# A change to a kernel

A Trainium2 kernel in Tile. Each change is traced through the code before it is run; then its result is given, and at the end why.

## The inputs

The reference program's inputs, by name, type and shape:

~~~text
L0_attn_x: float32 [32, 256, 128]
L0_attn_norm_gamma: float32 [128]
L0_attn_norm_beta: float32 [128]
L0_attn_in_w: float32 [128, 768]
L0_attn_in_b: float32 [768]
L0_attn_conv_w: float32 [256, 1, 3]
L0_attn_conv_b: float32 [256]
L0_attn_A_log: float32 [256, 64]
L0_attn_B_p: float32 [256, 64]
L0_attn_C_p: float32 [256, 64]
L0_attn_D_p: float32 [256]
L0_attn_out_w: float32 [256, 128]
L0_attn_out_b: float32 [128]
L0_ffn_gate_w: float32 [16, 128]
L0_ffn_Wg: float32 [16, 256, 128]
L0_ffn_Wu: float32 [16, 256, 128]
L0_ffn_Wd: float32 [16, 128, 256]
L0_ffn_Ws_g: float32 [256, 128]
L0_ffn_Ws_u: float32 [256, 128]
L0_ffn_Ws_d: float32 [128, 256]
L1_attn_qkv_w: float32 [128, 384]
L1_attn_qkv_b: float32 [384]
L1_attn_gate_w: float32 [128, 128]
L1_attn_gate_b: float32 [128]
L1_attn_ln_g: float32 [128]
L1_attn_ln_b: float32 [128]
L1_ffn_gate_w: float32 [128, 8]
L1_ffn_gate_b: float32 [8]
L1_ffn_w1: float32 [8, 128, 512]
L1_ffn_b1: float32 [8, 512]
L1_ffn_w2: float32 [8, 512, 128]
L1_ffn_b2: float32 [8, 128]
L1_ffn_ws1: float32 [128, 512]
L1_ffn_bs1: float32 [512]
L1_ffn_ws2: float32 [512, 128]
L1_ffn_bs2: float32 [128]
L2_attn_W_dq: float32 [128, 32]
L2_attn_W_uq: float32 [32, 128]
L2_attn_W_dkv: float32 [128, 32]
L2_attn_W_uk: float32 [32, 128]
L2_attn_W_uv: float32 [32, 128]
L2_attn_W_o: float32 [128, 128]
L2_ffn_base_W: float32 [128, 128]
L2_ffn_base_b: float32 [128]
L2_ffn_shared_A: float32 [16, 128]
L2_ffn_shared_B: float32 [128, 16]
L2_ffn_routed_A: float32 [6, 16, 128]
L2_ffn_routed_B: float32 [6, 128, 16]
L2_ffn_router_W: float32 [6, 128]
L2_ffn_router_b: float32 [6]
L3_attn_W_in: float32 [128, 128]
L3_attn_b_in: float32 [128]
L3_attn_W_out: float32 [128, 128]
L3_attn_b_out: float32 [128]
L3_attn_decay: float32 []
L3_attn_mix: float32 []
L3_ffn_in_proj_w: float32 [384, 128]
L3_ffn_in_proj_b: float32 [384]
L3_ffn_out_proj_w: float32 [128, 128]
L3_ffn_out_proj_b: float32 [128]
L3_ffn_ln1_g: float32 [128]
L3_ffn_ln1_b: float32 [128]
L3_ffn_ln2_g: float32 [128]
L3_ffn_ln2_b: float32 [128]
L3_ffn_w_group: float32 [128, 4]
L3_ffn_b_group: float32 [4]
L3_ffn_w_expert: float32 [4, 128, 2]
L3_ffn_b_expert: float32 [4, 2]
L3_ffn_w1: float32 [8, 128, 256]
L3_ffn_b1: float32 [8, 256]
L3_ffn_w2: float32 [8, 256, 128]
L3_ffn_b2: float32 [8, 128]
~~~

## The kernel

This version passes the check below. Parts that the changes do not touch are left out, as marked.

~~~python
import itertools
from contextlib import ExitStack
import numpy as np
import concourse.bass as bass
import concourse.tile as tile
from concourse import mybir
from concourse.masks import make_identity
F32 = mybir.dt.float32
BF16 = mybir.dt.bfloat16
F32R = mybir.dt.float32r
AF = mybir.ActivationFunctionType
ALU = mybir.AluOpType
AX = mybir.AxisListType
PSUM = bass.MemoryType.PSUM
DRAM = bass.MemoryType.DRAM
P = 128
NB, SEQ, D = 32, 256, 128
NT = NB * SEQ // P
NBLK = NT // 4
LN_EPS = 1e-5
NEG = -1e30
class Ctx:
    def __init__(self, tc, ins, es):
        self.tc, self.nc, self.ins = tc, tc.nc, ins
        nc = self.nc
        self.cp = es.enter_context(tc.tile_pool(name="persist", bufs=1))
        cp = self.cp
        self.x = cp.tile([P, NT, D], F32, name="x_sb")
        self.ident = cp.tile([P, P], F32, name="ident")
        make_identity(nc, self.ident)
        self.ones = cp.tile([1, P], F32, name="ones_row")
        nc.gpsimd.memset(self.ones, 1.0)
    def pool(self, es, name, bufs=1, space=None):
        kw = {} if space is None else {"space": space}
        return es.enter_context(self.tc.tile_pool(name=name, bufs=bufs, **kw))
    def load(self, pool, name, src=None, shape=None, eng=None):
        src = self.ins[name] if src is None else src
        t = pool.tile(list(shape or src.shape), F32, name=f"w_{name}")
        (eng or self.nc.sync).dma_start(t, src)
        return t
    def load_bcast(self, pool, name, n):
        t = pool.tile([P, n], F32, name=f"b_{name}")
        self.nc.sync.dma_start(t, self.ins[name].partition_broadcast(P))
        return t
    def rsqrt(self, pool, v, tag):
        nc = self.nc
        shape = list(v.shape)
        r = pool.tile(shape, F32, name=f"r_{tag}")
        t = pool.tile(shape, F32, name=f"t_{tag}")
        nc.scalar.activation(t, v, AF.Sqrt)
        nc.vector.reciprocal(r, t)
        nc.vector.tensor_mul(t, r, r)
        nc.vector.tensor_mul(t, t, v)
        nc.vector.tensor_scalar(t, t, -0.5, 1.5, ALU.mult, ALU.add)
        nc.vector.tensor_mul(r, r, t)
        return r
    def ln_stats(self, pool, src, tag, double=False):
        nc = self.nc
        st = pool.tile([P, NT, 6], F32, name=f"st_{tag}")
        for j in range(NT):
            nc.vector.bn_stats(st[:, j, :], src[:, j, :])
        mean = pool.tile([P, NT], F32, name=f"mean_{tag}")
        dif = pool.tile([P, NT], F32, name=f"dif_{tag}")
        m2 = pool.tile([P, NT], F32, name=f"m2_{tag}")
# ... lines 65 to 70 left out
        ve = pool.tile([P, NT], F32, name=f"ve_{tag}")
# ... lines 72 to 75 left out
        v2 = pool.tile([P, NT], F32, name=f"v2_{tag}")
# ... lines 77 to 81 left out
        return mean, r, r2
    def normed(self, out, j, mean, r, src=None):
        src = self.x if src is None else src
        self.nc.vector.tensor_scalar(
            out, src[:, j, :], mean[:, j : j + 1], r[:, j : j + 1], ALU.subtract, ALU.mult
        )
    def transpose4(self, ps, xn):
        for i in range(4):
            self.nc.tensor.transpose(ps[:, i * P : (i + 1) * P], xn[:, i, :], self.ident)
    def block_rows(self, pool, name, n):
        nc = self.nc
        m = pool.tile([P, n], F32, name=name)
        nc.vector.tensor_reduce(
            m, self.ident.rearrange("p (n k) -> p n k", n=n), axis=AX.X, op=ALU.add
        )
        return m
    def softmax(self, pool, out, lg):
        nc = self.nc
        n, k = lg.shape[1:]
        m = pool.tile([P, n], F32, name=f"sm_{n}")
        nc.vector.tensor_reduce(m, lg, axis=AX.X, op=ALU.max)
        nc.vector.tensor_sub(out, lg, m.unsqueeze(2).to_broadcast([P, n, k]))
        nc.scalar.activation(out, out, AF.Exp)
        nc.vector.tensor_reduce(m, out, axis=AX.X, op=ALU.add)
        nc.vector.reciprocal(m, m)
        nc.vector.tensor_mul(out, out, m.unsqueeze(2).to_broadcast([P, n, k]))
    def causal(self, pool, name="tri"):
        nc = self.nc
        m = pool.tile([P, P], F32, name=name)
        nc.gpsimd.memset(m, 1.0)
        nc.gpsimd.affine_select(
            out=m, in_=m, pattern=[[1, P]], compare_op=ALU.is_ge, fill=0.0, base=0,
            channel_multiplier=-1,
        )
        return m
    def top(self, pool, v, count):
        nc = self.nc
        n, k = v.shape[1:]
        beat = pool.tile([P, n, k, k], F32, name=f"beat{k}")
# ... lines 121 to 128 left out
        m = pool.tile([P, n, k], F32, name=f"top{k}")
# ... lines 130 to 132 left out
    def to_channels(self, dst, pp, wk, stats, affine=None):
        nc = self.nc
        for blk in range(NBLK):
            xn = wk.tile([P, 4, D], F32, name="xn")
            for i in range(4):
                self.normed(xn[:, i, :], 4 * blk + i, *stats)
            t = pp.tile([P, 512], F32, name="t")
# ... lines 140 to 146 left out
def l0_attn(K):
    nc, ins = K.nc, K.ins
    DI, NS, KW = 256, 64, 384
    GC = 4
    with ExitStack() as es:
        sp = K.pool(es, "a0", 1)
        wk = K.pool(es, "a0w", 2)
# ... lines 154 to 157 left out
        cols = K.load(sp, "a0_cols")
        gamma, beta = cols[:, 0:1], cols[:, 1:2]
        bias_v, bias_g, d_p = cols[:, 2:4], cols[:, 4:6], cols[:, 6:8]
        hT = sp.tile([P, NB, SEQ + 2], F32, name="hT")
        u = sp.tile([P, DI, 2, NB], F32, name="u")
# ... lines 163 to 165 left out
        kpad = [dram.tile([P, KW], F32, name=f"kpad{c}") for c in range(2)]
# ... lines 167 to 174 left out
        tt = sp.tile([P, SEQ], F32, name="tt")
# ... lines 176 to 179 left out
        kk = sp.tile([P, 2, KW], F32, name="kk")
        nc.gpsimd.memset(kk, 0.0)
        def impulse(c):
            acc = kk[:, c, 0:SEQ]
            for n in range(NS):
                e = kw.tile([P, SEQ], F32, name="e")
                last = nc.scalar.activation(e, tt, AF.Exp, scale=a_t[:, c, n : n + 1])
                nc.vector.scalar_tensor_tensor(
                    acc, e, b_t[:, c, n : n + 1], acc, ALU.mult, ALU.add
                )
            k0 = kk[:, c, SEQ - 1 : SEQ]
            nc.vector.tensor_add(k0, k0, d_p[:, c : c + 1])
            nc.sync.dma_start(kpad[c], kk[:, c, :])
            return last.ins
        exps = impulse(0)
        with ExitStack() as ks:
            kp = K.pool(ks, "a0k", 1)
            cw = kp.tile([P, 3, DI], F32, name="cw")
            nc.sync.dma_start(cw, ins["a0_conv_w"].partition_broadcast(P))
            wc = sp.tile([P, 3, DI], F32, name="wc")
# ... lines 200 to 202 left out
            brow = sp.tile([4, DI], F32, name="brow")
            cwr = kp.tile([4, DI], F32, name="cwr")
            inb = kp.tile([4, DI], F32, name="inb")
# ... lines 206 to 210 left out
            valid = sp.tile([4, SEQ], F32, name="valid")
# ... lines 212 to 217 left out
        with ExitStack() as ps:
# ... lines 219 to 221 left out
            for blk in range(NBLK):
                xn = wk.tile([P, 4, D], F32, name="xn")
                x0 = wk.tile([P, 4, D], F32, name="x0")
# ... lines 225 to 227 left out
                t = pt.tile([P, 512], F32, name="t")
# ... lines 229 to 235 left out
                for b in (2 * blk, 2 * blk + 1):
                    up = pu.tile([P, 2, DI], F32, name="up")
# ... lines 238 to 252 left out
        with ExitStack() as ps:
            tp = K.pool(ps, "a0tp", 4)
            py = K.pool(ps, "a0py", 3, PSUM)
            for g in range(DI // 8):
                yp = py.tile([P, 8, 2 * NB], F32, name="yp")
                for q in range(8 // GC):
                    c0 = g * 8 + q * GC
                    tz = tp.tile([P, GC, SEQ], F32, name="tz")
# ... lines 261 to 278 left out
        with ExitStack() as ps:
# ... lines 280 to 283 left out
            for blk in range(NBLK):
                z = gw.tile([P, 2, 512], F32, name="z")
                rhs = hT[:, 2 * blk : 2 * blk + 2, 1 : SEQ + 1]
                for c in range(2):
                    yT = py.tile([P, 512], F32, name="yT")
# ... lines 289 to 293 left out
                    v = pg.tile([P, 512], F32, name="v")
                    g = pg.tile([P, 512], F32, name="g")
# ... lines 296 to 301 left out
                    sv = gw.tile([P, 512], F32, name="sv")
                    sg = gw.tile([P, 512], F32, name="sg")
# ... lines 304 to 314 left out
                o = po.tile([P, 4, D], F32, name="o")
# ... lines 316 to 326 left out
def l0_ffn(K):
    nc, ins = K.nc, K.ins
    NE, CAP, F = 16, 32, 256
    ES = NE * CAP
    with ExitStack() as es:
        sp = K.pool(es, "f0", 1)
        xn = sp.tile([P, NT, D], F32, name="xn")
        idx = sp.tile([P, 4, CAP], F32, name="idx")
        tab = sp.tile([P, 4, 2, 8, 4], F32, name="tab")
# ... lines 336 to 340 left out
        same_e = sp.tile([P, NE], F32, name="same_e")
# ... lines 342 to 344 left out
        sel_b = sp.tile([P, 8, P], F32, name="sel_b")
# ... lines 346 to 350 left out
        rep = sp.tile([64, 2, 4, CAP], F32, name="rep")
# ... lines 352 to 356 left out
        tok = sp.tile([P, 2], F32, name="tok")
# ... lines 358 to 361 left out
        pos = sp.tile([P, SEQ], F32, name="pos")
# ... lines 363 to 366 left out
        with ExitStack() as ts:
            xp = K.pool(ts, "f0x", 1)
            wk = K.pool(ts, "f0w", 2)
            xnT = xp.tile([P, NBLK, 512], F32, name="xnT")
            sc = xp.tile([P, 2, NB, NE], F32, name="sc")
            with ExitStack() as ps:
                pt = K.pool(ps, "f0pt", 2, PSUM)
                pl = K.pool(ps, "f0pl", 1, PSUM)
                lg = pl.tile([P, 2, NB, NE], F32, name="lg")
                for blk in range(NBLK):
                    for j in range(4 * blk, 4 * blk + 4):
                        K.normed(xn[:, j, :], j, mean, r)
                    t = pt.tile([P, 512], F32, name="t")
# ... lines 380 to 392 left out
            def choose(q):
                t = pt.tile([P, SEQ], F32, name="st")
# ... lines 395 to 399 left out
                s = wk.tile([P, SEQ], F32, name="s")
                nc.vector.tensor_copy(s, t)
                vi = wk.tile([P, 2, CAP], F32, name="vi")
                iu = wk.tile([P, CAP], mybir.dt.uint32, name="iu")
                for k in range(CAP // 8):
# ... lines 405 to 407 left out
                    if k < CAP // 8 - 1:
                        nxt = wk.tile([P, SEQ], F32, name="s")
# ... lines 410 to 413 left out
                vt = pt.tile([64, P], F32, name="vt")
                nc.tensor.transpose(vt, vi.rearrange("p k s -> p (k s)"), K.ident)
                vs = wk.tile([64, P], F32, name="vs")
                nc.vector.tensor_copy(vs, vt)
                o = pt.tile([P, 2, P], F32, name="st")
# ... lines 419 to 423 left out
                own = wk.tile([P, 64, 4], F32, name="own")
# ... lines 425 to 431 left out
            def shared(blk):
                h = wk.tile([P, 2, 512], F32, name="h")
                for c in range(2):
                    g = pg.tile([P, 512], F32, name="g")
                    u = pg.tile([P, 512], F32, name="u")
# ... lines 437 to 441 left out
                o = po.tile([P, 4, D], F32, name="o")
# ... lines 443 to 454 left out
        xs = K.pool(es, "f0s", 1).tile([P, 4, NB, 4, CAP], F32, name="xs")
        ew = K.pool(es, "f0e", 3)
        def expert(e):
            return (
                K.load(ew, "f0_wg", ins["f0_wg"][e]),
                K.load(ew, "f0_wu", ins["f0_wu"][e]),
                K.load(ew, "f0_wd", ins["f0_wd"][e].rearrange("(c p) d -> p c d", p=P), [P, 2, D]),
            )
        experts = [expert(0), expert(1)]
        with ExitStack() as ps:
# ... lines 465 to 467 left out
            for q in range(4):
                bd = gw.tile([P, NE, CAP], F32, name="bd")
# ... lines 470 to 473 left out
                for b8 in range(8):
                    b = 8 * q + b8
                    ib = pi.tile([P, ES], F32, name="ib")
# ... lines 477 to 480 left out
                    xg = px.tile([P, ES], F32, name="xg")
                    for h in range(2):
                        pick = gw.tile([P, ES], F32, name=f"pick{h}")
# ... lines 484 to 493 left out
        with ExitStack() as ps:
# ... lines 495 to 497 left out
            for e in range(NE):
# ... lines 499 to 501 left out
                for hb in range(2):
                    xe = xs[:, e // 4, 16 * hb : 16 * hb + 16, e % 4, :]
                    h = hw.tile([P, 2, 512], F32, name="h")
                    for c in range(2):
                        g = pg.tile([P, 512], F32, name="g")
                        u = pg.tile([P, 512], F32, name="u")
# ... lines 508 to 512 left out
                    o = po.tile([P, 512], F32, name="o")
# ... lines 514 to 516 left out
        with ExitStack() as ps:
# ... lines 518 to 520 left out
            for b in range(NB):
                t = pt.tile([P, 4, D], F32, name="t")
                eo = bw.tile([P, 4, D], F32, name="eo")
                put = bw.tile([P, 4, SEQ], F32, name="put")
# ... lines 525 to 533 left out
                o = po.tile([P, 2, D], F32, name="o")
# ... lines 535 to 542 left out
def l1_attn(K):
    nc, ins = K.nc, K.ins
    with ExitStack() as es:
        sp = K.pool(es, "a1", 1)
        wk = K.pool(es, "a1w", 3)
        w = K.load(sp, "a1_w")
        wq, wkk, wv, wg = (w[:, i * D : (i + 1) * D] for i in range(4))
        bv = K.load(sp, "a1_bv")
        cols = K.load(sp, "a1_cols")
        bq, bk, bg, gamma, beta = (cols[:, i : i + 1] for i in range(5))
        mean, _, r2 = K.ln_stats(sp, K.x, "a1", double=True)
        xnT = sp.tile([P, NBLK, 512], F32, name="xnT")
        kg = sp.tile([P, NBLK, 512], F32, name="kg")
        tri = K.causal(sp)
        mask = sp.tile([P, 3, P], F32, name="mask")
# ... lines 558 to 560 left out
        vs = [sp.tile([P, 4, D + 1], F32, name=f"v{i}") for i in range(2)]
        for v in vs:
            nc.gpsimd.memset(v[:, :, D : D + 1], 1.0)
        with ExitStack() as ps:
# ... lines 565 to 567 left out
            for blk in range(NBLK):
                gp = pk.tile([P, 512], F32, name="gp")
                kp = pk.tile([P, 512], F32, name="kp")
                nc.tensor.matmul(gp, wg, xnT[:, blk, :], start=True, stop=True)
                nc.tensor.matmul(kp, wkk, xnT[:, blk, :], start=True, stop=True)
                sg = wk.tile([P, 512], F32, name="sg")
                nc.scalar.activation(sg, gp, AF.Sigmoid, bias=bg)
                nc.vector.scalar_tensor_tensor(kg[:, blk, :], kp, bk, sg, ALU.add, ALU.mult)
        with ExitStack() as ps:
# ... lines 577 to 580 left out
            for blk in range(NBLK):
                qp = pq.tile([P, 512], F32, name="qp")
                nc.tensor.matmul(qp, wq, xnT[:, blk, :], start=True, stop=True)
                q = wk.tile([P, 512], F32, name="q")
                k = wk.tile([P, 512], F32, name="k")
                qr = wk.tile([P, 512], F32, name="qr")
# ... lines 587 to 594 left out
                vp = pv.tile([P, 4, D], F32, name="vp")
# ... lines 596 to 604 left out
                for b in range(2):
                    c = b * SEQ
                    at = pa.tile([P, 3, P], F32, name="at")
# ... lines 608 to 614 left out
                    a = wk.tile([P, 3, P], F32, name="a")
                    nc.vector.tensor_mul(a, at, mask)
                    o = po.tile([P, 2, D + 1], F32, name="o")
# ... lines 618 to 623 left out
                    den = wk.tile([P, 2], F32, name="den")
# ... lines 625 to 631 left out
def l1_ffn(K):
    nc, ins = K.nc, K.ins
    NE, F = 8, 512
    FC = F // P
    with ExitStack() as es:
        sp = K.pool(es, "f1", 1)
        ew = K.pool(es, "f1e", 2)
        def expert(e):
            return (
                K.load(ew, "f1_w1", ins["f1_w1"][e]),
                K.load(ew, "f1_w2", ins["f1_w2"][e].rearrange("(c p) d -> p c d", p=P), [P, FC, D]),
            )
# ... lines 644 to 649 left out
        xnT = sp.tile([P, NBLK, 512], F32, name="xnT")
        cmb = sp.tile([P, NT, NE + 1], F32, name="cmb")
        cmbT = sp.tile([NE + 1, NBLK, 512], F32, name="cmbT")
        nc.gpsimd.memset(cmb, 1.0)
        with ExitStack() as ps:
# ... lines 655 to 659 left out
            lp = pl.tile([P, NT, NE], F32, name="lp")
# ... lines 661 to 668 left out
            lg = cp.tile([P, NT, NE], F32, name="lg")
            nc.scalar.copy(lg, lp)
            top = K.top(cp, lg, 2)
            m = cp.tile([P, NT], F32, name="m")
# ... lines 673 to 681 left out
            for blk in range(NBLK):
                t = pp.tile([NE + 1, 512], F32, name="ct")
# ... lines 684 to 689 left out
        for e in range(NE + 1):
# ... lines 691 to 693 left out
            for blk in range(NBLK):
                h = hw.tile([P, FC, 512], F32, name="h")
                for c in range(FC):
                    hp = ph.tile([P, 512], F32, name="hp")
# ... lines 698 to 700 left out
                    nc.scalar.activation(
                        h[:, c, :], hp, AF.Gelu, bias=b1[:, e * FC + c : e * FC + c + 1]
                    )
                o = po.tile([P, 4, D], F32, name="o")
                for i in range(4):
                    for c in range(FC):
                        nc.tensor.matmul(
                            o[:, i, :], h[:, c, i * P : (i + 1) * P], w2[:, c, :],
                            start=c == 0, stop=c == FC - 1 and e < NE,
                        )
                    if e == NE:
                        nc.tensor.matmul(
                            o[:, i, :], cmbT[:, blk, i * P : (i + 1) * P], b2,
                            start=False, stop=True,
                        )
                if e == NE:
# ... lines 717 to 725 left out
HEADS, HD = 16, 8
PAIRS = HEADS // 2
ONE = HD
LEAD = 12
RING = 4
TOP = 48
def attention(K, es, tag, rows, wq, wk, wv, qb, kb, bv, wo, bo, dst, causal):
    nc = K.nc
    sp = K.pool(es, tag + "s", 1)
    xp = K.pool(es, tag + "x", 2)
    hp = K.pool(es, tag + "h", 2)
    wp = K.pool(es, tag + "w", 2)
    ep = K.pool(es, tag + "e", 8)
    dp = K.pool(es, tag + "d", 3, DRAM)
    ps = K.pool(es, tag + "ps", 2, PSUM)
# ... lines 741 to 743 left out
    val = [sp.tile([P, 2, HEADS, 32], F32, name=f"val{i}") for i in range(RING)]
# ... lines 745 to 747 left out
    keys = [sp.tile([P, PAIRS, SEQ], F32R, name=f"k{i}") for i in range(RING)]
    qs = [sp.tile([P, PAIRS, SEQ], F32R, name=f"q{i}") for i in range(RING)]
    for k, q in zip(keys, qs):
        nc.gpsimd.memset(k.bitcast(F32), 1.0)
        nc.gpsimd.memset(q.bitcast(F32), 0.0)
    nh = 3 if causal else 4
    used = nh * P
    spans = [(0, P), (P, used)] if causal else [(0, SEQ), (SEQ, used)]
    hide = {}
    if causal:
        eye = sp.tile([P, P], BF16, name="eye")
        nc.vector.tensor_copy(eye, K.ident)
        for name, sign in (("q", 1), ("k", -1)):
            hide[name] = sp.tile([P, 2, P], BF16, name=f"hide{name}")
            nc.gpsimd.memset(hide[name], 0.0)
            nc.gpsimd.affine_select(
                out=hide[name], in_=hide[name], pattern=[[0, 2], [-sign, P]],
                compare_op=ALU.is_ge, fill=NEG, base=0, channel_multiplier=sign,
            )
    def cover(t, name):
        nc.tensor.matmul(
            t.rearrange("p (n q) -> p n q", n=3)[:, 0:3:2, :], eye, hide[name],
            start=False, stop=True,
        )
    xT_of, tops, exps, out_of, on_of, oT_of = {}, {}, {}, {}, {}, {}
    def turn(b):
        x = rows(b)
        t = pm.tile([P, SEQ], F32, name="m")
        for h in range(2):
            nc.tensor.transpose(t[:, h * P : (h + 1) * P], x[:, h, :], K.ident)
        xT_of[b] = xp.tile([P, SEQ], F32, name="xT")
        nc.scalar.copy(xT_of[b], t)
    def project(b):
        t = pm.tile([P, 2, SEQ], F32, name="m")
        for i, w in enumerate((wq, wk)):
            nc.tensor.matmul(t[:, i, :], w, xT_of[b], start=True, stop=True)
        for i, (bias, to) in enumerate(((qb, qs[b % RING]), (kb, keys[b % RING]))):
            half = [hp.tile([P, SEQ], F32R, name=f"half{n}") for n in range(2)]
            hi, lo = half
            if bias is None:
                nc.scalar.copy(hi, t[:, i, :])
                nc.vector.tensor_sub(lo, t[:, i, :], hi.bitcast(F32))
            else:
                nc.scalar.activation(hi, t[:, i, :], AF.Identity, bias=bias)
                nc.vector.scalar_tensor_tensor(
                    lo, t[:, i, :], bias, hi.bitcast(F32), ALU.add, ALU.subtract
                )
            d = dp.tile([2, 2, P, SEQ], F32, name=f"d{i}")
            for n in range(2):
                nc.sync.dma_start(
                    (d[n] if i == 0 else d[:, n]).rearrange("r p s -> p r s"),
                    half[n].bitcast(F32).unsqueeze(1).to_broadcast([P, 2, SEQ]),
                )
            d = d.rearrange("m n (c j p) s -> j (m n c) p s", j=2, p=PAIRS)
            for j in range(2):
                nc.sync.dma_start(to[64 * j : 64 * j + 4 * HD].bitcast(F32), d[j])
    def contents(b):
        xT = xT_of.pop(b)
        t = pm.tile([P, 2, P], F32, name="m")
        if bv is not None:
            nc.tensor.matmul(
                t, K.ones, bv.unsqueeze(1).to_broadcast([1, 2, P]), start=True, stop=False
            )
        for h in range(2):
            nc.tensor.matmul(
                t[:, h, :], xT[:, h * P : (h + 1) * P], wv,
                start=bv is None, stop=bv is None or h == 1,
            )
        nc.scalar.copy(val[b % RING][:, :, :, 0:HD], t.rearrange("p h (n c) -> p h n c", c=HD))
    def highs(b, p, j):
        q, k = qs[b % RING], keys[b % RING]
        if j == 1:
            out_of["s"] = ps.tile([P, 2, 512], F32, name="s")
        s = out_of["s"]
        r = slice(64 * j, 64 * j + TOP)
        for h, (lo, hi) in enumerate(spans):
            nc.tensor.matmul(
                s[:, j, lo:hi], q[r, p, h * P : (h + 1) * P], k[r, p, 0 : hi - lo],
                start=h == 0, stop=not causal and h == 1,
            )
            yield
        if causal:
            cover(s[:, j, 0:used], "q")
        yield
    def maxima(b, p):
        if p == 0:
            tops[b] = wp.tile([P, 3 if causal else 2, 2, PAIRS], F32, name="top")
        n = 3 if causal else 2
        nc.vector.tensor_reduce(
            tops[b][:, :, :, p].rearrange("q h j -> q j h"),
            out_of["s"][:, :, 0:used].rearrange("q j (h k) -> q j h k", h=n), axis=AX.X,
            op=ALU.max, negate=True,
        )
    def lower(b):
        top = tops.pop(b)
        if causal:
            nc.vector.tensor_tensor(top[:, 1], top[:, 1], top[:, 2], ALU.min)
        cut = wp.tile([P, 2, 2, HEADS], F32, name="cut")
        high = wp.tile([P, 2, HEADS], F32R, name="high")
        top = top[:, 0:2].rearrange("q h j p -> q h (j p)")
        nc.vector.tensor_copy(high, top)
        nc.vector.tensor_copy(cut[:, :, 0, :], high.bitcast(F32))
        nc.vector.tensor_sub(cut[:, :, 1, :], top, high.bitcast(F32))
        t = pm.tile([2 * HEADS, 2, P], F32, name="m")
        for h in range(2):
            nc.tensor.transpose(
                t[:, h, :], cut[:, h].rearrange("q i n -> q (i n)"), K.ident
            )
        row = wp.tile([2 * HEADS, SEQ], F32R, name="row")
        nc.vector.tensor_copy(row, t.rearrange("n h q -> n (h q)"))
        for i in range(2):
            for j in range(2):
                r = i * HEADS + j * PAIRS
                at = 64 * j + TOP + i
                nc.sync.dma_start(
                    qs[b % RING][at : at + 1].bitcast(F32), row[r : r + PAIRS].bitcast(F32)
                )
    def weights(b, p, j):
        q, k = qs[b % RING], keys[b % RING]
        r = slice(64 * j, 64 * j + 64)
        t = pt.tile([P, used], F32, name="t")
        for kh in range(2):
            late = kh * P if causal else 0
            nc.tensor.matmul(
                t[:, kh * SEQ : kh * SEQ + SEQ - late], k[r, p, kh * P : (kh + 1) * P],
                q[r, p, late:SEQ], start=kh == 0, stop=not causal and kh == 1,
            )
            yield
        if causal:
            cover(t, "k")
        e = exps[2 * p + j] = ep.tile([P, used], F32, name="e")
        nc.scalar.activation(e, t, AF.Exp)
        yield
    def values(b, g, kh):
        if kh == 0 and g == 0:
            out_of[b] = xp.tile([P, 4, SEQ], F32, name="out")
        if kh == 0 and g % 2 == 0:
            out_of[b, 0] = pa.tile([P, 2, SEQ], F32, name="o")
        o = out_of[b, 0][:, g % 2]
        late = kh * P if causal else 0
        for i in range(4):
            nc.tensor.matmul(
                o[32 * i : 32 * i + 32, late:SEQ], val[b % RING][:, kh, 4 * g + i, :],
                exps[4 * g + i][:, kh * SEQ : kh * SEQ + SEQ - late],
                start=kh == 0, stop=kh == 1, tile_position=(0, 32 * i),
            )
        if kh and g % 2:
            nc.scalar.copy(out_of[b][:, g - 1 : g + 1, :], out_of.pop((b, 0)))
    def heads(b, h):
        t = pm.tile([P, 4, P], F32, name="m")
        for g in range(4):
            nc.tensor.transpose(t[:, g, :], out_of[b][:, g, h * P : (h + 1) * P], K.ident)
        t = t.rearrange("p g (i c) -> p (g i) c", c=32)
        rec = wp.tile([P, HEADS], F32, name="rec")
        on = on_of[b, h] = wp.tile([P, HEADS, HD], F32, name="on")
        nc.vector.reciprocal(rec, t[:, :, ONE])
        nc.vector.tensor_mul(on, t[:, :, 0:HD], rec.unsqueeze(2).to_broadcast([P, HEADS, HD]))
    def back(b, h):
        if h == 0:
            oT_of[b] = wp.tile([P, SEQ], F32, name="oT")
        else:
            out_of.pop(b)
        t = pm.tile([P, P], F32, name="m")
        nc.tensor.transpose(t, on_of.pop((b, h)).rearrange("p n c -> p (n c)"), K.ident)
        nc.scalar.copy(oT_of[b][:, h * P : (h + 1) * P], t)
    def join(b):
        oT = oT_of.pop(b)
        t = pm.tile([P, 2, P], F32, name="m")
        if bo is not None:
            nc.tensor.matmul(
                t, K.ones, bo.unsqueeze(1).to_broadcast([1, 2, P]), start=True, stop=False
            )
        for h in range(2):
            nc.tensor.matmul(
                t[:, h, :], oT[:, h * P : (h + 1) * P], wo,
                start=bo is None, stop=bo is None or h == 1,
            )
        y = dst[:, 2 * b : 2 * b + 2, :]
        nc.vector.tensor_add(y, y, t)
    total = NB * PAIRS
    def step(t):
        b, p = t // PAIRS, t % PAIRS
        now = 0 <= t < total
        a = t + LEAD
        for j in range(2):
            both = [weights(b, p, j)] if now else []
            if a < total:
                both.append(highs(a // PAIRS, a % PAIRS, 1 - j))
            for _ in itertools.zip_longest(*both):
                pass
        if a < total:
            maxima(a // PAIRS, a % PAIRS)
        v = t - 2
        if 0 <= v < total:
            values(v // PAIRS, v % PAIRS // 2, v % 2)
        ahead, known = b + RING - 1, (a - 1) // PAIRS
        fetch = RING <= ahead < NB
        before = 1 <= b <= NB
        if p == 0 and fetch:
            turn(ahead)
        if p == 1 and fetch:
            project(ahead)
        if p == 2 and before:
            heads(b - 1, 0)
        if p == 3 and before:
            back(b - 1, 0)
        if p == 3 and fetch:
            contents(ahead)
        if a % PAIRS == 0 and 0 <= known < NB:
            lower(known)
        if p == 5 and before:
            heads(b - 1, 1)
        if p == 6 and before:
            back(b - 1, 1)
        if p == 7 and before:
            join(b - 1)
    with K.tc.manual_schedule(engines={nc.tensor.engine, nc.scalar.engine, nc.vector.engine}):
        for b in range(RING):
# ... lines 966 to 968 left out
        for t in range(-LEAD, total + PAIRS):
            step(t)
def l2_attn(K):
    nc, ins = K.nc, K.ins
    DC = 32
    with ExitStack() as es:
        sp = K.pool(es, "a2", 1)
        xw = K.pool(es, "a2x", 2)
        wo = K.load(sp, "a2_wo")
        w = sp.tile([P, 3, P], F32, name="wqkv")
        mean, r = K.ln_stats(sp, K.x, "a2")
        with ExitStack() as ps:
            wp = K.pool(ps, "a2w", 1)
            pp = K.pool(ps, "a2p", 1, PSUM)
            up = K.load(wp, "a2_up")
            down = K.load(wp, "a2_down", ins["a2_down"].rearrange("n r d -> r n d"), [DC, 2, D])
            t = pp.tile([P, 3, P], F32, name="t")
            for n, i in ((0, 0), (1, 1), (2, 1)):
                nc.tensor.matmul(
                    t[:, n, :], down[:, i, :], up[:, n * P : (n + 1) * P], start=True, stop=True
                )
            nc.vector.tensor_scalar_mul(w[:, 0, :], t[:, 0, :], HD**-0.5)
            nc.vector.tensor_copy(w[:, 1:3, :], t[:, 1:3, :])
        def rows(b):
            xn = xw.tile([P, 2, D], F32, name="xn")
            for i in range(2):
                j = 2 * b + i
                nc.gpsimd.tensor_scalar(
                    xn[:, i, :], K.x[:, j, :], mean[:, j : j + 1], r[:, j : j + 1],
                    ALU.subtract, ALU.mult,
                )
            return xn
        attention(
            K, es, "a2", rows, w[:, 0, :], w[:, 1, :], w[:, 2, :], None, None, None, wo, None,
            K.x, True,
        )
def l2_ffn(K):
    nc, ins = K.nc, K.ins
    NE, R = 6, 16
    NR = R * (NE + 1)
    with ExitStack() as es:
        sp = K.pool(es, "f2", 1)
        wk = K.pool(es, "f2w", 3)
        base = K.load(sp, "f2_base")
        down = K.load(sp, "f2_down")
        up = K.load(sp, "f2_up")
# ... lines 1015 to 1017 left out
        xnT = sp.tile([P, NBLK, 512], F32, name="xnT")
        gate = sp.tile([P, NT, NE], F32, name="gate")
        with ExitStack() as ps:
# ... lines 1021 to 1023 left out
            lg = pl.tile([P, NT, NE], F32, name="lg")
            nc.tensor.matmul(
                lg, K.ones, rb.unsqueeze(1).to_broadcast([1, NT, NE]), start=True, stop=False
            )
            for j in range(NT):
                nc.tensor.matmul(
                    lg[:, j, :], xnT[:, j // 4, j % 4 * P : (j % 4 + 1) * P], rw,
                    start=False, stop=j == NT - 1,
                )
            K.softmax(sp, gate, lg)
        top = K.top(sp, gate, 2)
        nc.vector.tensor_mul(gate, gate, top)
        den = sp.tile([P, NT], F32, name="den")
        nc.vector.tensor_reduce(den, gate, axis=AX.X, op=ALU.add)
        nc.vector.tensor_scalar_add(den, den, 1e-6)
        nc.vector.reciprocal(den, den)
        nc.vector.tensor_mul(gate, gate, den.unsqueeze(2).to_broadcast([P, NT, NE]))
        hs = [sp.tile([P, 4, NR + 1], F32, name=f"h{i}") for i in range(2)]
        for h in hs:
            nc.gpsimd.memset(h[:, :, NR : NR + 1], 1.0)
        with ExitStack() as ps:
# ... lines 1045 to 1047 left out
            for blk in range(NBLK):
                hp = ph.tile([P, 4, NR], F32, name="hp")
# ... lines 1050 to 1060 left out
                t = pp.tile([NR + 1, 512], F32, name="t")
                for i in range(4):
                    nc.tensor.transpose(t[:, i * P : (i + 1) * P], h[:, i, :], K.ident)
                hT = wk.tile([NR + 1, 512], F32, name="hT")
                nc.scalar.copy(hT, t)
                o = po.tile([P, 4, D], F32, name="o")
# ... lines 1067 to 1072 left out
def l3_attn(K):
    nc, ins = K.nc, K.ins
    with ExitStack() as es:
        sp = K.pool(es, "a3", 1)
        wk = K.pool(es, "a3w", 3)
# ... lines 1078 to 1083 left out
        w_now = sp.tile([P, D], F32, name="w_now")
        w_old = sp.tile([P, D], F32, name="w_old")
        rest = sp.tile([P, 1], F32, name="rest")
# ... lines 1087 to 1089 left out
        decay = sp.tile([P, SEQ], F32, name="decay")
        nc.vector.tensor_copy(decay, dm[:, 0:1].to_broadcast([P, SEQ]))
        xnT = [sp.tile([P, 2, SEQ + 1], F32, name=f"xnT{i}") for i in range(3)]
# ... lines 1093 to 1097 left out
        for blk in range(NBLK):
            xn = wk.tile([P, 4, D], F32, name="xn")
            for i in range(4):
                K.normed(xn[:, i, :], 4 * blk + i, mean, r)
            t = pp.tile([P, 512], F32, name="t")
# ... lines 1103 to 1105 left out
            hp = ph.tile([P, 512], F32, name="hp")
            nc.tensor.matmul(hp, w_now, xt[:, :, 1 : SEQ + 1], start=True, stop=False)
            nc.tensor.matmul(hp, w_old, xt[:, :, 0:SEQ], start=False, stop=True)
            h = wk.tile([P, 2, SEQ], F32, name="h")
            nc.scalar.activation(h.rearrange("p b s -> p (b s)"), hp, AF.Relu, bias=b_in)
            st = wk.tile([P, 2, SEQ], F32, name="st")
# ... lines 1112 to 1115 left out
            o = po.tile([P, 4, D], F32, name="o")
            nc.tensor.matmul(
                o, K.ones, b_out.unsqueeze(1).to_broadcast([1, 4, D]), start=True, stop=False
            )
            for i in range(4):
                nc.tensor.matmul(
                    o[:, i, :], st[:, i // 2, i % 2 * P : (i % 2 + 1) * P], w_out,
                    start=False, stop=i == 3,
                )
            xb = K.x[:, 4 * blk : 4 * blk + 4, :]
            nc.vector.tensor_add(xb, xb, o)
def l3_ffn(K):
    nc, ins = K.nc, K.ins
    NG, NE, F = 4, 8, 256
    FC = F // P
    with ExitStack() as es:
        sp = K.pool(es, "f3", 1)
        y = sp.tile([P, NT, D], F32, name="y")
        def channels(pp):
            for blk in range(NBLK):
                t = pp.tile([P, 512], F32, name="t")
                K.transpose4(t, y[:, 4 * blk : 4 * blk + 4, :])
                nc.scalar.copy(xnT[:, blk, :], t)
        with ExitStack() as ps:
            wp = K.pool(ps, "f3w", 1)
            mean, r = K.ln_stats(wp, K.x, "f3")
            def rows(b):
                for j in (2 * b, 2 * b + 1):
                    nc.gpsimd.tensor_scalar(
                        y[:, j, :], K.x[:, j, :], mean[:, j : j + 1], r[:, j : j + 1],
                        ALU.subtract, ALU.mult,
                    )
                return y[:, 2 * b : 2 * b + 2, :]
            qkv = K.load(wp, "f3_qkv")
            wq, wk, wv = qkv[:, 0:P], qkv[:, P : 2 * P], qkv[:, 2 * P :]
            wo = K.load(wp, "f3_wo")
            cols = K.load(wp, "f3_cols")
            bv, bo = K.load(wp, "f3_bv"), K.load(wp, "f3_bo")
            qb, kb = cols[:, 0:1], cols[:, 1:2]
            nc.vector.tensor_scalar_mul(wq, wq, HD**-0.5)
            nc.vector.tensor_scalar_mul(qb, qb, HD**-0.5)
            attention(K, ps, "f3", rows, wq, wk, wv, qb, kb, bv, wo, bo, y, False)
        sp = K.pool(es, "f3m", 1)
        xnT = sp.tile([P, NBLK, 512], F32, name="xnT")
        ew = K.pool(es, "f3e", 2)
        def expert(e):
            return (
                K.load(ew, "f3_w1", ins["f3_w1"][e]),
                K.load(ew, "f3_w2", ins["f3_w2"][e].rearrange("(c p) d -> p c d", p=P), [P, FC, D]),
            )
# ... lines 1166 to 1171 left out
        def affine(t, i):
            n = t.shape[1]
            nc.gpsimd.tensor_mul(t, t, ln[:, i : i + 1, :].to_broadcast([P, n, D]))
            nc.gpsimd.tensor_add(t, t, ln[:, i + 1 : i + 2, :].to_broadcast([P, n, D]))
        cmb = sp.tile([P, NT, NE], F32, name="cmb")
        with ExitStack() as ps:
# ... lines 1178 to 1187 left out
            bank = pl.tile([P, 2, 512], F32, name="ge")
            ge = bank[:, :, 0 : n * (NG + NE)].rearrange("p h (n e) -> p h n e", n=n)
            for h in range(2):
                nc.tensor.matmul(
                    ge[:, h], K.ones, gate_b.unsqueeze(1).to_broadcast([1, n, NG + NE]),
                    start=True, stop=False,
                )
                for j in range(n):
                    t = h * n + j
                    nc.tensor.matmul(
                        ge[:, h, j, :], xnT[:, t // 4, t % 4 * P : (t % 4 + 1) * P], gate_w,
                        start=False, stop=j == n - 1,
                    )
            lg = gp.tile([P, NT, NG], F32, name="lg")
            le = gp.tile([P, NT, NE], F32, name="le")
# ... lines 1203 to 1216 left out
            for blk in range(NBLK):
                t = pp.tile([NE, 512], F32, name="ct")
                for i in range(4):
                    nc.tensor.transpose(t[:, i * P : (i + 1) * P], cmb[:, 4 * blk + i, :], K.ident)
                cT = cw.tile([NE, 512], F32, name="cT")
                nc.scalar.copy(cT, t)
                o = po.tile([P, 4, D], F32, name="o")
# ... lines 1224 to 1229 left out
        with ExitStack() as ps:
# ... lines 1231 to 1233 left out
            for e in range(NE):
# ... lines 1235 to 1237 left out
                for blk in range(NBLK):
                    h = hw.tile([P, FC, 512], F32, name="h")
                    for c in range(FC):
                        hp = ph.tile([P, 512], F32, name="hp")
# ... lines 1242 to 1247 left out
                    o = po.tile([P, 4, D], F32, name="o")
# ... lines 1249 to 1268 left out
STAGES = [l0_attn, l0_ffn, l1_attn, l1_ffn, l2_attn, l2_ffn, l3_attn, l3_ffn]
def build(tc, ins, out, stages=None):
    with ExitStack() as es:
        K = Ctx(tc, ins, es)
# ... lines 1273 to 1280 left out
        dst = out.rearrange("(j p) d -> p j d", p=P)
# ... lines 1282 to 1285 left out
def layout(i):
    def col(*vs):
        return np.ascontiguousarray(
            np.concatenate([np.asarray(v).reshape(-1, P).T for v in vs], axis=1)
        )
    def row(v):
        return np.asarray(v).reshape(1, -1)
    L = {"x": np.asarray(i["L0_attn_x"]).reshape(NB * SEQ, D)}
# ... lines 1294 to 1297 left out
    L["a0_conv_w"] = a["conv_w"][:, 0, :].T
    L["a0_conv_b"] = row(a["conv_b"])
    L["a0_A"], L["a0_B"], L["a0_C"] = a["A_log"], a["B_p"], a["C_p"]
    L["a0_out_w"], L["a0_out_b"] = a["out_w"], row(a["out_b"])
    a = {k[7:]: np.asarray(v) for k, v in i.items() if k.startswith("L0_ffn_")}
    L["f0_gate_w"] = a["gate_w"].T
# ... lines 1304 to 1307 left out
    L["a1_w"] = np.concatenate([a["qkv_w"], a["gate_w"]], axis=1)
    L["a1_cols"] = col(a["qkv_b"][:256], a["gate_b"], a["ln_g"], a["ln_b"])
    L["a1_bv"] = row(a["qkv_b"][256:])
    a = {k[7:]: np.asarray(v) for k, v in i.items() if k.startswith("L1_ffn_")}
    L["f1_gate_w"], L["f1_gate_b"] = a["gate_w"], row(a["gate_b"])
    L["f1_w1"] = np.concatenate([a["w1"], a["ws1"][None]])
    L["f1_w2"] = np.concatenate([a["w2"], a["ws2"][None]])
    L["f1_b1"] = col(a["b1"], a["bs1"])
    L["f1_b2"] = np.concatenate([a["b2"], row(a["bs2"])])
    def paired(w):
        w = np.asarray(w)
        w = w.reshape(w.shape[0], PAIRS, 2, HD).transpose(0, 3, 2, 1)
        return w.reshape(w.shape[0], HEADS * HD)
    a = {k[8:]: np.asarray(v) for k, v in i.items() if k.startswith("L2_attn_")}
    L["a2_down"] = np.stack([a["W_dq"].T, a["W_dkv"].T])
    L["a2_up"] = np.concatenate([paired(a["W_uq"]), paired(a["W_uk"]), a["W_uv"]], axis=1)
    L["a2_wo"] = a["W_o"]
    a = {k[7:]: np.asarray(v) for k, v in i.items() if k.startswith("L2_ffn_")}
    L["f2_base"] = a["base_W"].T
    L["f2_down"] = np.concatenate([a["shared_A"], a["routed_A"].reshape(-1, D)]).T
    L["f2_up"] = np.concatenate(
        [a["shared_B"].T, a["routed_B"].transpose(0, 2, 1).reshape(-1, D), row(a["base_b"])]
    )
    L["f2_router_w"], L["f2_router_b"] = a["router_W"].T, row(a["router_b"])
    a = {k[8:]: np.asarray(v) for k, v in i.items() if k.startswith("L3_attn_")}
    L["a3_w_in"], L["a3_w_out"] = a["W_in"].T, a["W_out"].T
    L["a3_b_in"], L["a3_b_out"] = col(a["b_in"]), row(a["b_out"])
    L["a3_dm"] = row(np.stack([a["decay"], a["mix"]]))
    a = {k[7:]: np.asarray(v) for k, v in i.items() if k.startswith("L3_ffn_")}
    w, b = a["in_proj_w"].T, row(a["in_proj_b"])
    L["f3_qkv"] = np.concatenate(
        [paired(w[:, :D]), paired(w[:, D : 2 * D]), w[:, 2 * D :]], axis=1
    )
    L["f3_cols"] = col(paired(b[:, :D]), paired(b[:, D : 2 * D]))
    L["f3_bv"], L["f3_wo"], L["f3_bo"] = b[:, 2 * D :], a["out_proj_w"].T, row(a["out_proj_b"])
    L["f3_ln"] = row(np.stack([a["ln1_g"], a["ln1_b"], a["ln2_g"], a["ln2_b"]]))
    L["f3_gate_w"] = np.concatenate(
        [a["w_group"], a["w_expert"].transpose(1, 0, 2).reshape(D, -1)], axis=1
    )
    L["f3_gate_b"] = row(np.concatenate([a["b_group"], a["b_expert"].reshape(-1)]))
    L["f3_w1"], L["f3_b1"] = a["w1"], col(a["b1"])
    L["f3_w2"], L["f3_b2"] = a["w2"], a["b2"]
    return {k: np.ascontiguousarray(v) for k, v in L.items()}
def kernel(**inputs):
    import concourse.bacc as bacc
    from concourse.bass_utils import run_bass_kernel_spmd
    nc = bacc.Bacc("TRN2", target_bir_lowering=False, num_devices=1)
    arrays = layout(inputs)
    ins = {
        n: nc.dram_tensor(f"in_{n}", a.shape, mybir.dt.from_np(a.dtype), kind="ExternalInput").ap()
        for n, a in arrays.items()
    }
    out = nc.dram_tensor("out_0", (NB * SEQ, D), F32, kind="ExternalOutput").ap()
    with tile.TileContext(nc) as tc:
        build(tc, ins, out)
    r = run_bass_kernel_spmd(nc, [{f"in_{n}": a for n, a in arrays.items()}], core_ids=[0])
    return r.results[0]["out_0"].reshape(NB, SEQ, D)
~~~

## The check

Each version is built for the chip and then run in the instruction-level simulator with its race detector on. The run must end, and the outputs must be finite and agree with the reference within bounds. A version can fail by a data race, a semaphore race, a deadlock, NaN or inf, wrong values, a read of memory that it has not written, or a refusal by the build. The simulator fills memory that was never written with NaN and refuses most reads of bytes that still belong to an earlier tile. Tile gives a tile its slot at its first write; tiles of one tag take their slots in the order in which the code first writes them, while other ready work may be reordered; a deadlock over slots is found when the kernel is built.

## Change 1, to the kernel above

~~~diff
--- before.py
+++ after.py
@@ -727,9 +727,10 @@
 PAIRS = HEADS // 2
 ONE = HD
 LEAD = 12
+FIRST = 2
 RING = 4
 TOP = 48
-def attention(K, es, tag, rows, wq, wk, wv, qb, kb, bv, wo, bo, dst, causal):
+def attention(K, es, tag, rows, wq, wk, wv, qb, kb, wo, bias, dst, causal):
     nc = K.nc
     sp = K.pool(es, tag + "s", 1)
     xp = K.pool(es, tag + "x", 2)
@@ -764,11 +765,14 @@
                 out=hide[name], in_=hide[name], pattern=[[0, 2], [-sign, P]],
                 compare_op=ALU.is_ge, fill=NEG, base=0, channel_multiplier=sign,
             )
-    def cover(t, name):
-        nc.tensor.matmul(
-            t.rearrange("p (n q) -> p n q", n=3)[:, 0:3:2, :], eye, hide[name],
-            start=False, stop=True,
-        )
+    def cover(t, name, j):
+        for n in (j, 1 - j):
+            r = slice(64 * n, 64 * n + 64)
+            nc.tensor.matmul(
+                t.rearrange("p (n q) -> p n q", n=3)[:, 0:3:2, :], eye[r], hide[name][r],
+                start=False, stop=n != j,
+            )
+            yield
     xT_of, tops, exps, out_of, on_of, oT_of = {}, {}, {}, {}, {}, {}
     def turn(b):
         x = rows(b)
@@ -777,6 +781,9 @@
             nc.tensor.transpose(t[:, h * P : (h + 1) * P], x[:, h, :], K.ident)
         xT_of[b] = xp.tile([P, SEQ], F32, name="xT")
         nc.scalar.copy(xT_of[b], t)
+        if bias is not None:
+            y = dst[:, 2 * b : 2 * b + 2, :]
+            nc.gpsimd.tensor_add(y, y, bias.unsqueeze(1).to_broadcast([P, 2, D]))
     def project(b):
         t = pm.tile([P, 2, SEQ], F32, name="m")
         for i, w in enumerate((wq, wk)):
@@ -804,14 +811,9 @@
     def contents(b):
         xT = xT_of.pop(b)
         t = pm.tile([P, 2, P], F32, name="m")
-        if bv is not None:
-            nc.tensor.matmul(
-                t, K.ones, bv.unsqueeze(1).to_broadcast([1, 2, P]), start=True, stop=False
-            )
         for h in range(2):
             nc.tensor.matmul(
-                t[:, h, :], xT[:, h * P : (h + 1) * P], wv,
-                start=bv is None, stop=bv is None or h == 1,
+                t[:, h, :], xT[:, h * P : (h + 1) * P], wv, start=True, stop=True
             )
         nc.scalar.copy(val[b % RING][:, :, :, 0:HD], t.rearrange("p h (n c) -> p h n c", c=HD))
     def highs(b, p, j):
@@ -827,8 +829,7 @@
             )
             yield
         if causal:
-            cover(s[:, j, 0:used], "q")
-        yield
+            yield from cover(s[:, j, 0:used], "q", j)
     def maxima(b, p):
         if p == 0:
             tops[b] = wp.tile([P, 3 if causal else 2, 2, PAIRS], F32, name="top")
@@ -838,16 +839,18 @@
             out_of["s"][:, :, 0:used].rearrange("q j (h k) -> q j h k", h=n), axis=AX.X,
             op=ALU.max, negate=True,
         )
-    def lower(b):
+    def halve(b):
         top = tops.pop(b)
         if causal:
             nc.vector.tensor_tensor(top[:, 1], top[:, 1], top[:, 2], ALU.min)
-        cut = wp.tile([P, 2, 2, HEADS], F32, name="cut")
+        cut = tops[b] = wp.tile([P, 2, 2, HEADS], F32, name="cut")
         high = wp.tile([P, 2, HEADS], F32R, name="high")
         top = top[:, 0:2].rearrange("q h j p -> q h (j p)")
         nc.vector.tensor_copy(high, top)
         nc.vector.tensor_copy(cut[:, :, 0, :], high.bitcast(F32))
         nc.vector.tensor_sub(cut[:, :, 1, :], top, high.bitcast(F32))
+    def lower(b):
+        cut = tops.pop(b)
         t = pm.tile([2 * HEADS, 2, P], F32, name="m")
         for h in range(2):
             nc.tensor.transpose(
@@ -874,7 +877,7 @@
             )
             yield
         if causal:
-            cover(t, "k")
+            yield from cover(t, "k", j)
         e = exps[2 * p + j] = ep.tile([P, used], F32, name="e")
         nc.scalar.activation(e, t, AF.Exp)
         yield
@@ -913,14 +916,9 @@
     def join(b):
         oT = oT_of.pop(b)
         t = pm.tile([P, 2, P], F32, name="m")
-        if bo is not None:
-            nc.tensor.matmul(
-                t, K.ones, bo.unsqueeze(1).to_broadcast([1, 2, P]), start=True, stop=False
-            )
         for h in range(2):
             nc.tensor.matmul(
-                t[:, h, :], oT[:, h * P : (h + 1) * P], wo,
-                start=bo is None, stop=bo is None or h == 1,
+                t[:, h, :], oT[:, h * P : (h + 1) * P], wo, start=True, stop=True
             )
         y = dst[:, 2 * b : 2 * b + 2, :]
         nc.vector.tensor_add(y, y, t)
@@ -940,33 +938,36 @@
         v = t - 2
         if 0 <= v < total:
             values(v // PAIRS, v % PAIRS // 2, v % 2)
-        ahead, known = b + RING - 1, (a - 1) // PAIRS
-        fetch = RING <= ahead < NB
-        before = 1 <= b <= NB
+        ahead, known = b + RING - 1, a // PAIRS - 1
+        fetch = FIRST <= ahead < NB
+        known = known if 0 <= known < NB else None
+        before = b - 1 if 1 <= b <= NB else None
+        if p == 0 and 2 <= b <= NB + 1:
+            join(b - 2)
         if p == 0 and fetch:
             turn(ahead)
         if p == 1 and fetch:
             project(ahead)
-        if p == 2 and before:
-            heads(b - 1, 0)
-        if p == 3 and before:
-            back(b - 1, 0)
-        if p == 3 and fetch:
+        if p == 3 and before is not None:
+            heads(before, 0)
+        if p == 4 and before is not None:
+            back(before, 0)
+        if p == 4 and fetch:
             contents(ahead)
-        if a % PAIRS == 0 and 0 <= known < NB:
+        if a % PAIRS == 0 and known is not None:
+            halve(known)
+        if a % PAIRS == 1 and known is not None:
             lower(known)
-        if p == 5 and before:
-            heads(b - 1, 1)
-        if p == 6 and before:
-            back(b - 1, 1)
-        if p == 7 and before:
-            join(b - 1)
+        if p == 6 and before is not None:
+            heads(before, 1)
+        if p == 7 and before is not None:
+            back(before, 1)
     with K.tc.manual_schedule(engines={nc.tensor.engine, nc.scalar.engine, nc.vector.engine}):
-        for b in range(RING):
+        for b in range(FIRST):
             turn(b)
             project(b)
             contents(b)
-        for t in range(-LEAD, total + PAIRS):
+        for t in range(-LEAD, total + PAIRS + 1):
             step(t)
 def l2_attn(K):
     nc, ins = K.nc, K.ins
@@ -999,8 +1000,7 @@
                 )
             return xn
         attention(
-            K, es, "a2", rows, w[:, 0, :], w[:, 1, :], w[:, 2, :], None, None, None, wo, None,
-            K.x, True,
+            K, es, "a2", rows, w[:, 0, :], w[:, 1, :], w[:, 2, :], None, None, wo, None, K.x, True,
         )
 def l2_ffn(K):
     nc, ins = K.nc, K.ins
@@ -1150,11 +1150,20 @@
             wq, wk, wv = qkv[:, 0:P], qkv[:, P : 2 * P], qkv[:, 2 * P :]
             wo = K.load(wp, "f3_wo")
             cols = K.load(wp, "f3_cols")
-            bv, bo = K.load(wp, "f3_bv"), K.load(wp, "f3_bo")
-            qb, kb = cols[:, 0:1], cols[:, 1:2]
+            bo = K.load(wp, "f3_bo")
+            qb, kb, bv = cols[:, 0:1], cols[:, 1:2], cols[:, 2:3]
             nc.vector.tensor_scalar_mul(wq, wq, HD**-0.5)
             nc.vector.tensor_scalar_mul(qb, qb, HD**-0.5)
-            attention(K, ps, "f3", rows, wq, wk, wv, qb, kb, bv, wo, bo, y, False)
+            bias = wp.tile([P, D], F32, name="bias")
+            with ExitStack() as bs:
+                pb = K.pool(bs, "f3pb0", 1, PSUM)
+                bvs = wp.tile([P, P], F32, name="bvs")
+                nc.vector.tensor_copy(bvs, bv.to_broadcast([P, P]))
+                t = pb.tile([P, D], F32, name="t")
+                nc.tensor.matmul(t, bvs, wo, start=True, stop=False)
+                nc.tensor.matmul(t, K.ones, bo, start=False, stop=True)
+                nc.vector.tensor_copy(bias, t)
+            attention(K, ps, "f3", rows, wq, wk, wv, qb, kb, wo, bias, y, False)
         sp = K.pool(es, "f3m", 1)
         xnT = sp.tile([P, NBLK, 512], F32, name="xnT")
         ew = K.pool(es, "f3e", 2)
@@ -1338,8 +1347,8 @@
     L["f3_qkv"] = np.concatenate(
         [paired(w[:, :D]), paired(w[:, D : 2 * D]), w[:, 2 * D :]], axis=1
     )
-    L["f3_cols"] = col(paired(b[:, :D]), paired(b[:, D : 2 * D]))
-    L["f3_bv"], L["f3_wo"], L["f3_bo"] = b[:, 2 * D :], a["out_proj_w"].T, row(a["out_proj_b"])
+    L["f3_cols"] = col(paired(b[:, :D]), paired(b[:, D : 2 * D]), b[:, 2 * D :])
+    L["f3_wo"], L["f3_bo"] = a["out_proj_w"].T, row(a["out_proj_b"])
     L["f3_ln"] = row(np.stack([a["ln1_g"], a["ln1_b"], a["ln2_g"], a["ln2_b"]]))
     L["f3_gate_w"] = np.concatenate(
         [a["w_group"], a["w_expert"].transpose(1, 0, 2).reshape(D, -1)], axis=1
~~~

### Trace

1. The hunks, in order.
   - `FIRST = 2`; `attention` loses `bv`, `bo` and gains `bias`.
   - `cover` becomes a generator of two 64-row matmuls into the same PSUM region.
   - `turn` gains a gpsimd add of `bias` into `dst`.
   - `contents` and `join` lose their bias matmuls; `highs` and `weights` use `yield from cover`.
   - `lower` splits into `halve` (vector work, tag `cut`, kept in `tops[b]`) and `lower` (transposes, `row`, DMAs).
   - `step` moves `heads`, `back`, `contents` and `join`; the prologue shrinks to two batches and the range grows by one.
   - `l3_ffn` computes `bias` in a short PSUM pool; `f3_cols` gains a third column and `f3_bv` goes.

2. Cover values. For j=0, n runs 0 then 1: `eye[0:64]` with `hide[0:64]`, then rows 64:128. Each contracts 64 rows at start partition 0 or 64, which agree between both operands. Output row p receives `hide[p]` from the half that holds p and a sum of zeros times a finite -1e30 from the other. The sum equals the old 128-row product. `stop=n != j` is false first and true second.

3. Accumulation bits. In `highs` the h=0 matmul has `start=True` and clears the bank of `s[:, j]`; h=1 writes columns 128:384 with the bits clear. Both covers add to columns 0:128 and 256:384, already set. `weights` does the same in `t`. No second start falls inside either group, and `s` gives each j a 2 KiB bank.

4. Do the two cover halves collide in their bank? The Trainium skill's PSUM page says that different row tiles must not access one bank at once and that software must keep them apart. In a middle step, t=0, j=0, the `zip_longest` order is W1(rows 0), H1(rows 64), W2, H2, Wc(0), Hc(64), Wc'(64), Hc'(0). Wc' shares its row half with Hc, which lies between it and Wc, so the paired writes at one moment go to `t` and to `s`, different banks. That spacing exists only with both generators.

5. The solo trips: at t=-12 only `highs` runs, so Hc(64) and Hc'(0) are adjacent, with different row halves and one bank. At t=244 to 255, a ≥ 256 and only `weights` runs, with the same adjacency. Tile gives two TensorE instructions queue order only. On the chip this is an exposed hazard under step 4's rule. Matmuls start and complete in program order per the skill's TensorE page, but overlap in time is allowed across row groups. Whether the check models overlap between two instructions of the one TensorE queue is not shown by the printed lines. This stays open as the main risk; executed in order the sums are right.

6. Generator counts. Causal `weights` yields 2+2+1, `highs` 2+2; the exp is emitted in the fifth round, after both covers. Non-causal `highs` lost one trailing yield; its two matmuls are still both emitted. `maxima` follows the loop. Nothing is skipped.

7. First batches. The prologue prepares 0 and 1. t=-12 has b=-2, p=4, ahead=1, not fetched. t=-8: ahead=2, `turn(2)`; t=-7 `project(2)`; t=-4 `contents(2)`. `highs(2)` begins at a=16, t=4. Batch 3 is projected at t=1 and first read at t=12. Does any batch get read before being written? Batch 2's `values` starts at t=18, long after.

8. Ring reuse. `project(b+3)` at t=8b+1 overwrites slot (b-1)%4, last read by `weights` at 8b-1. `contents(b+3)` at 8b+4 overwrites `val`, last used by `values` at 8b+1, before it in program order. Tile orders both.

9. `halve` and `lower`. a=8 (t=-4): `maxima(1,0)` creates `tops[1]`, then `halve(0)` pops `tops[0]` and stores `cut`. a=9: `lower(0)` pops it, at t=-3, ahead of `weights(0)` at t=0. Last: a=256 gives known=31, a=257 lowers it, a=264 gives 32, hence None. Two `top` slots serve two live tiles. The DMA writes to rows 48 and 49 of each half precede the `weights` reads by three steps, with Tile's waits.

10. Late stages. `values(b)` ends at 8b+9; `heads(b,0)` is at 8b+11, `back` at 8b+12, `heads(b,1)` at 8b+14, `back` at 8b+15 and `join(b)` at 8b+16. `out` for b+2 starts at 8b+18, after the last read, so two slots do. `oT(b+1)` starts at 8b+20, after `join(b)`. The range ends at t=264: b=33, p=0, `join(31)`. `before` is 0 for the first batch, and `is not None` admits it.

11. Slot cycles under the fixed order: each `m` tile is filled and drained inside the function that takes it, so no function holds one across steps. `cut` is written by vector before the transposes in program order. The gpsimd add waits for `turn`'s transposes, which wait for that batch's earlier `rows` and for the drain of the earlier `m` tile; no instruction of that chain waits on a later one.

12. Bias arithmetic. `col` gives each 128-vector a column, so `f3_cols` is [128,3] and `cols[:, 2:3]` is bv in natural order, matching the unpaired wv. `bvs[k,m]=bv[k]`, so the matmul gives the sum of bv[k]·wo[k,d] in every row; the ones matmul adds bo from its [1,128] row. Attention weights divided by the `ONE` column sum to one, so moving bv past attention is exact up to rounding.

13. Use of `bias` on gpsimd: operands are SBUF, as GpSimd requires. `y` is normalised, transposed, then biased, then joined; all touch the same `y` bytes, so Tile orders the read before the add. l2 passes None. The call argument orders match the signature at both sites. Pool lines 741 to 743 are left out, but the temporary PSUM pool closes before `attention` opens its own.

14. Starts in `contents` and `join`: each half is one complete `start=True, stop=True` matmul. The second clears only bits of the first, not data, and nothing accumulates later.

15. Weighing: values, indices, slots and first writes all close. The riskiest new access is the adjacent pair of `cover` matmuls from different row halves into one bank in the solo trips; program order on TensorE closes it for values, while the bank-overlap rule leaves a residue of a flagged conflict. The forecast is a pass, with a bank conflict as the alternative.

Verdict before the run: it passes the check (chance of passing: 67 in 100).

### Result

The version failed with a data race.

~~~text
PsumBankConflict: PSUM bank conflict (core 0): PE WRITE(s_12129) and the earlier PE WRITE(s_12129) both use PSUM bank 1, partitions 0-31, and nothing orders them: the earlier instruction is PE instruction #5688 and engine PE is only synchronized with PE instructions through #5682. PSUM collision: two Tensor Engine matmuls from different row tiles (stationary operands at SBUF partitions 64 and 0, tiling mode 64x128) write the same PSUM bank quadrant (partitions 0-127 and 0-127) without ordering. The PE array runs different row tiles of one tiling mode concurrently; on trn2 this is NRT error 1004 (PSUM_COLLISION) at 4 or more fp32 columns per matmul and silently wrong sums at 1-2 columns.
Prior Instruction I-12132 :  PE Matmult out=[dt.float32@s_12129_set+512:[[1024, 128], [256, 2], [1, 128]]] in=[dt.bfloat16@hideq_12051_set+16384:[[256, 64], [1, 256]], dt.bfloat16@eye_12049_set+8192:[[128, 64], [1, 128]]] start_tensor_calc=False stop_tensor_calc=False tile_size=(64, 128) tile_position=(64, 0) ldweights=False 
Current Instruction I-12133 :  PE Matmult out=[dt.float32@s_12129_set+512:[[1024, 128], [256, 2], [1, 128]]] in=[dt.bfloat16@hideq_12051_set:[[256, 64], [1, 256]], dt.bfloat16@eye_12049_set:[[128, 64], [1, 128]]] start_tensor_calc=False stop_tensor_calc=True tile_size=(64, 128) tile_position=(0, 0) ldweights=False 
~~~

## Trying a fix

Step 5 found this. PE instruction #5688, I-12132, is its adjacent `Hc(64)`; I-12133 is `Hc'(0)`. Both write `s_12129`, bank 1, with synchronization only through #5682. The repair keeps each bank's two 64-row covers in row tile `j`, in paired trips as well.

~~~diff
--- before.py
+++ after.py
@@ -757,6 +757,13 @@
     hide = {}
     if causal:
+        def twice(src, name):
+            w = sp.tile([P, 2] + list(src.shape[1:]), BF16, name=name)
+            for n in range(2):
+                for i in range(2):
+                    nc.sync.dma_start(w[64 * i : 64 * i + 64, n], src[64 * n : 64 * n + 64])
+            return w
         eye = sp.tile([P, P], BF16, name="eye")
         nc.vector.tensor_copy(eye, K.ident)
+        eye = twice(eye, "eyes")
         for name, sign in (("q", 1), ("k", -1)):
             hide[name] = sp.tile([P, 2, P], BF16, name=f"hide{name}")
@@ -766,10 +773,11 @@
                 compare_op=ALU.is_ge, fill=NEG, base=0, channel_multiplier=sign,
             )
+            hide[name] = twice(hide[name], f"hides{name}")
     def cover(t, name, j):
-        for n in (j, 1 - j):
-            r = slice(64 * n, 64 * n + 64)
+        r = slice(64 * j, 64 * j + 64)
+        for n in range(2):
             nc.tensor.matmul(
-                t.rearrange("p (n q) -> p n q", n=3)[:, 0:3:2, :], eye[r], hide[name][r],
-                start=False, stop=n != j,
+                t.rearrange("p (n q) -> p n q", n=3)[:, 0:3:2, :], eye[r, n], hide[name][r, n],
+                start=False, stop=n == 1,
             )
             yield
~~~

Each half of `eye` and `hide` is present at partitions 0 and 64, so both covers of a bank use the row tile of its q-k matmuls and their sum stays the same. The three copies add 2.5 KiB per partition and twelve small DMAs, whose waits Tile supplies. SBUF room depends on left-out lines but is likely ample. A remaining risk is a further fault in the moved stages or the bias path, which this first message could hide. Chance of passing: 82 in 100.

The patched version passed the check.

The pass confirms that the race is gone, and the patched version was not run on a chip. The patch cures the fault: both covers of a bank now use row tile `j`, with or without a partner generator. The two 64-row covers stay. It costs 2.5 KiB per partition and twelve start-up DMAs. `weights` calls the same `cover`, so its solo trips are mended too.

## Why change 1 failed

The deciding rule is in the Trainium skill's PSUM page: different row tiles must not write one bank at once, and queue order does not prevent it. Before the change, `cover` was one matmul over all 128 rows, so it had no second 64-row tile that could meet the first in its bank.

A chip would be harmed: the output is 256 fp32 columns wide, and the same page reports error 1004 at four or more per matmul.

The trace in hindsight. Step 5 found the exact pair, "Hc(64) and Hc'(0) are adjacent, with different row halves and one bank", and cited the rule, then left it open because the checker's model was "not shown by the printed lines". Step 5 also names only t=-12 for `highs`; `now` is false for every t below 0, so `highs` runs alone from t=-12 to t=-1. Step 15 let program order close it "for values". That did not settle the hazard: ordered starts and completions do not keep the two writes apart in time, at this width a collision ends in error 1004, and the race detector was announced in the check.

Step 4 treated an intervening matmul as separation. Hc' follows Wc', which shares the row half of Hc but writes another bank; nothing printed shows that this orders Hc' after Hc. No run tested that pairing alone, and the patched version no longer contains it.

Step 10 says `values(b)` ends at 8b+9, and that and the other stage times recount correctly.

To carry over. When a full-height matmul is split into row halves, look for any two matmuls from different row tiles of one tiling mode that write one PSUM bank and quadrant, at the same columns or not, with nothing but TensorE queue order between them; that order does not make them safe.
